# A change to a kernel

A Trainium2 kernel in raw Bass. Each change is traced through the code before it is run; then its result is given, and at the end why.

## The inputs

From the reference program:

~~~python
kernel_name = 'mk_recurrent_d1_jaxref_r8_1667d9'
~~~

The reference program's inputs, by name, type and shape:

~~~text
L0_attn_hidden_states: float32 [2, 1024, 256]
L0_attn_in_proj_w: float32 [1344, 256]
L0_attn_conv_w: float32 [768, 4]
L0_attn_conv_b: float32 [768]
L0_attn_dt_bias: float32 [64]
L0_attn_A_log: float32 [64]
L0_attn_D: float32 [64]
L0_attn_norm_w: float32 [512]
L0_attn_out_proj_w: float32 [256, 512]
L0_ffn_router_w: float32 [256, 8]
L0_ffn_gate_w: float32 [8, 256, 512]
L0_ffn_up_w: float32 [8, 256, 512]
L0_ffn_down_w: float32 [8, 512, 256]
~~~

## The kernel

This version passes the check below. Parts that the changes do not touch are left out, as marked.

~~~python
from contextlib import ExitStack
import concourse.bass as bass
import numpy as np
from concourse import mybir
FP32 = mybir.dt.float32
I32 = mybir.dt.int32
U32 = mybir.dt.uint32
ALU = mybir.AluOpType
ACT = mybir.ActivationFunctionType
AX = mybir.AxisListType
P = 128
BATCH, SEQ, DM = 2, 1024, 256
DIN, HEADS, HD, NST, KC = 512, 64, 8, 128, 4
EXPERTS, DFF = 8, 512
EPS = 1e-5
TOK = BATCH * SEQ
TILES = TOK // P
TB = SEQ // P
GT = 4
GROUPS = TILES // GT
GW = GT * P
QB = TB // GT
DK = DM // P
HB = DIN // P
XB = HB + 2
LEVELS = 7
PAIRS = LEVELS // 2
TOP, SUF = PAIRS, PAIRS + 1
XSLOTS = SUF + 1
RW_X = DIN + HEADS
WIDE = 3
KF = DFF // P
NT = TILES + EXPERTS - 1
WE = DK * DFF * 2 + KF * DM
RW = HEADS + EXPERTS
XW = DM + 2
FXN = 4
WSLOTS = 2
FIN = 3
LAST = FIN * GT
RING_A, RING_D = 3, 5
C_ID, C_SUM, C_ONE, C_TRI = 0, 1, XSLOTS + 1, XSLOTS + 2
C_MASK = C_TRI + 1
C_REACH = C_MASK + PAIRS + 1
N_CONST = C_REACH + 5
V_BIAS, V_ALOG, V_D = 0, HEADS, 2 * HEADS
LOG1P_DEGREE = 8
FACTORS = LOG1P_DEGREE // 2
def times(lev, bit):
    return [t for t in range(P) if (t >> lev) & 1 == bit]
def sources_of(lev):
    low = times(lev, 0)
    return low if lev < WIDE else sorted(low, key=lambda t: (t % (1 << lev), t))
# ... lines 54 to 70 left out
def log1p_factors():
    cheb = np.polynomial.chebyshev.Chebyshev.interpolate(
        lambda u: np.log1p(u) / u, LOG1P_DEGREE, domain=[0, 1])
    lead = cheb.convert(kind=np.polynomial.Polynomial, domain=[0, 1], window=[0, 1]).coef[-1]
    roots = [r for r in cheb.roots() if r.imag > 0]
    assert len(roots) == FACTORS and lead > 0
    return [(s ** 0.5, -s ** 0.5 * r.real, s * r.imag ** 2)
            for r, s in zip(roots, [lead] + [1.0] * (FACTORS - 1))]
BLOCKS = HB + XB
CUT = [0, 2, 5, 8]
CHUNKS = {"rank": (1, 0), "conv": (0, 1), "flush": (0, 0), "pair": (3, 0), "head": (1, 1), "norm": (0, 0),
          "sort": (0, 0), "mid": (0, PAIRS + 3), "turn": (1, 0), "tail": (1, 0),
          "tx": (1, 0), "gu": (0, 2), "dn": (1, 0), "fy": (0, 0),
          "sum": (0, 0), "rn": (0, 0), "bring": (0, 0), "scale": (0, 0), "load": (0, 0), "fin": (0, 0), "last": (0, 0)}
ORDER = [HB + HB, HB + HB + 1, *range(HB, 2 * HB), *range(HB)]
AHEAD = 3
SORT_AT = 2
UNITS = [0, 1, 2, 2, 1, 2, 2, 1, 2, 2, 2, 2, 2, 2, 2]
TAIL_STEPS = {("tail", LAST - 1): [("rn", 0, 0), ("bring", 0, 0), ("bring", 1, 0)],
              ("head", LAST + 2): [("bring", 2, 0), ("bring", 3, 0)],
              ("tail", LAST): [("bring", 4, 0), ("bring", 5, 0)],
              ("head", LAST + 3): [("bring", 6, 0)],
              ("tail", LAST + 1): [("rn", 1, 0), *(("scale", g, 0) for g in range(FIN)),
                                   *(("load", g, 0) for g in range(FIN + 1))],
              ("tail", LAST + 2): [("rn", 2, 0)],
              ("sum", LAST + 3): [*(("fin", g, 0) for g in range(FIN)), *(("last", LAST + c, 0) for c in range(FIN))],
              ("tail", LAST + 3): [("rn", 3, 0), ("last", LAST + FIN, 0)]}
RN_TILES = [(0, LAST), (LAST, LAST + 2), (LAST + 2, LAST + 3), (LAST + 3, LAST + 4)]
def expert_unit(k):
    steps = [("tx", 0, 0)] * (k == 0)
    if k > 1:
        steps.append(("fy", k - 2, 0))
    if k < NT:
        steps.append(("gu", k, 0))
    if k + 1 < NT:
        steps.append(("tx", k + 1, 0))
    if 0 < k <= NT:
        steps.append(("dn", k - 1, 0))
    return steps
def tile_steps(t):
    u, last = t % TB, t // TB == BATCH - 1
    cut = CUT + [BLOCKS]
    ahead, early = t + 1 < TILES, u + 1 < TB
    conv = []
    if u < GT or not last:
        blocks = ORDER[cut[u % GT]:cut[u % GT + 1]]
        conv = [("conv", t // GT + 1, i) for i in blocks] + [("flush", t // GT + 1, blocks[-1])]
    done = sum(UNITS[:t])
    units = [expert_unit(k) for k in range(done, min(done + (UNITS[t] if t < len(UNITS) else 0), NT + 2))]
    steps = []
    if ahead:
        steps.append(("head", t + 1, 0))
    steps += conv[:-1] * early + [("norm", t - 1, 0)] * (u > 0) + conv[-1:] * early
    if u % GT == SORT_AT and conv:
        steps.append(("sort", t // GT + 1, 0))
    if ahead:
        steps += [("pair", t + 1, 0)] * (u % 2)
    for unit in units[:1]:
        steps += unit
    if u > 0:
        steps.append(("sum", t - 1, 0))
    steps.append(("mid", t, 0))
    if ahead:
        steps.append(("turn", t + 1, 0))
    steps += conv * (not early)
    for unit in units[1:]:
        steps += unit
    steps += [("tail", t - 1, 0)] * (u > 0)
    if not early:
        steps += [("norm", t, 0), ("sum", t, 0), ("tail", t, 0)]
    return steps
def schedule():
    first = [("conv", 0, i) for i in ORDER]
    steps = first[:5] + [("sort", 0, 0), ("rank", 0, 0)] + first[5:9] + [("pair", 0, 0)] + first[9:] + [
        ("flush", 0, ORDER[-1]), ("head", 0, 0), ("turn", 0, 0)]
    for t in range(TILES):
        for step in tile_steps(t):
            steps += [step] + TAIL_STEPS.get(step[:2], [])
    out, place, a, d = [], {}, 3 * GROUPS, 0
    for kind, t, i in steps:
        place[kind, t, i] = (a, d)
        out.append((kind, t, i, a, d))
        a, d = a + CHUNKS[kind][0], d + CHUNKS[kind][1]
    return out, place, a, d
def mixer_moe_kernel(nc, x_in, w_main, w_dr, conv_c, head_v, norm_c, w_out, w_gate, w_up, w_down,
                     consts, out):
    STEPS, AT, A_END, D_END = schedule()
    FIRST = STEPS.index(("pair", 0, 0, *AT["pair", 0, 0]))
    A_P1 = 3 * GROUPS
    FACTOR = [tuple(float(v) for v in f) for f in log1p_factors()]
    x_dram = x_in.rearrange("(t p) d -> p t d", p=P)
    xs_dram = nc.dram_tensor("x_by_expert", [NT * P, XW], FP32).ap()
    xr_dram = nc.dram_tensor("source_rows", [TILES, P, RW_X], FP32).ap()
    g_dram = nc.dram_tensor("gate_rows", [TOK + 2, DM], FP32).ap()
    o_dram = nc.dram_tensor("mixer_rows", [TOK, DM], FP32).ap()
# ... lines 166 to 169 left out
    with ExitStack() as ctx:
        def sb(name, cols, dt=FP32):
            return ctx.enter_context(nc.sbuf_tensor(name, [P, cols], dt))
        def sem(name):
            return ctx.enter_context(nc.semaphore(name))
        CONST = sb("CONST", N_CONST * P)[:, :].rearrange("p (m t) -> p m t", m=N_CONST)
        W_MAIN = sb("W_MAIN", DK * 2 * (DIN + P))[:, :].rearrange("p (k n) -> p k n", k=DK)
        W_DR = sb("W_DR", DK * RW)[:, :].rearrange("p (k n) -> p k n", k=DK)
        CONVC = sb("CONVC", XB * 5)[:, :].rearrange("p (b j) -> p b j", j=5)
        HEADV = sb("HEADV", 3 * HEADS)
        DPART = sb("DPART", 1)
        NORMC = sb("NORMC", HB)
        W_OUT = sb("W_OUT", HB * DM)[:, :].rearrange("p (b n) -> p b n", b=HB)
        DT = sb("DT", TILES * HEADS)
        DA = sb("DA", TILES * HEADS)
        PROB = sb("PROB", TILES)
        POS = sb("POS", TILES, U32)
        EXPERT_OF = sb("EXPERT_OF", NT + 1, I32)
        MHALF = sb("MHALF", TILES)
        VARS = sb("VARS", TILES)
        RNORM = sb("RNORM", TILES)
        EPSB = sb("EPSB", 1)
        EA = sb("EA", HEADS)
        ZERO = sb("ZERO", XW)[:, :]
        ARENA_COLS = 44500
        ARENA = sb("ARENA", ARENA_COLS)
        place = [0]
        def part(cols):
            at = place[0]
            place[0] += cols
            assert place[0] <= ARENA_COLS, place[0]
            return ARENA[:, at:at + cols]
        XNT_FLAT = part(DK * TOK)
        XNT = XNT_FLAT.rearrange("p (k t) -> p k t", k=DK)
        HIST = part(XB * (KC - 1)).rearrange("p (b j) -> p b j", b=XB)
        CARRY = part(XB * (KC - 1)).rearrange("p (b j) -> p b j", b=XB)
        CTERM = part(XB * (KC - 1)).rearrange("p (b j) -> p b j", b=XB)
        XBC, GATE = [], []
# ... lines 208 to 213 left out
        WEXP = part(WSLOTS * WE).rearrange("p (e c) -> p e c", e=WSLOTS)
        FX = [part(XW) for _ in range(FXN)]
        FXT = [part(DM).rearrange("p (k t) -> p k t", k=DK) for _ in range(2)]
        FT = part(DFF)
        FH = [part(DFF) for _ in range(2)]
        TZ, OC = part(DM), part(DM)
        FY = [part(DM) for _ in range(2)]
        TOKENS = part(NT).bitcast(U32)
        PB = part(NT)
        rows_at = place[0]
        XS = [part(XSLOTS * RW_X).rearrange("p (l c) -> p l c", l=XSLOTS) for _ in range(2)]
        E = part(XSLOTS * P).rearrange("p (l c h) -> p l c h", l=XSLOTS, c=2)
        ETOT = [part(P).rearrange("p (c h) -> p c h", c=2) for _ in range(2)]
        E2 = [part(XSLOTS * HEADS).rearrange("p (l h) -> p l h", l=XSLOTS) for _ in range(2)]
        GM = [part((PAIRS + 1) * P).rearrange("p (l t) -> p l t", l=PAIRS + 1) for _ in range(2)]
        GD = [part(1) for _ in range(2)]
        GJUNK = part(P)
        BC_FLAT = part(2 * PAIRS * GW)
        BC = BC_FLAT.rearrange("p (w j c n) -> p w j c n", w=2, j=PAIRS, c=GT)
        W0 = [part(P) for _ in range(2)]
        ET = [part((LEVELS + 2) * 64) for _ in range(4)]
        ETS = [part(P) for _ in range(2)]
        DAR = [part(2 * HEADS) for _ in range(2)]
        Y = [part(DIN).rearrange("p (b t) -> p b t", b=HB) for _ in range(2)]
        SQ = part(DIN).rearrange("p (b t) -> p b t", b=HB)
        SQS = GJUNK
        S = part(DIN)
        S1 = part(DIN)
        BT = [part(P) for _ in range(2)]
        O_FLAT = part(GT * DM)
        O = [O_FLAT[:, i * DM:(i + 1) * DM] for i in range(GT)]
        ZERO1 = O_FLAT[:, 0:XW]
        SPP = part(GT * HEADS)
        SPQ = part(FACTORS * GT * HEADS).rearrange("p (f c) -> p f c", f=FACTORS)
        SPB = part(FACTORS)
        place[0] = conv_end
        X = part(TILES * XW).rearrange("p (t d) -> p t d", d=XW)
        XN = X
        STATS = part(TILES * 6).rearrange("p (t s) -> p t s", t=TILES)
        MV = part(TILES * 2).rearrange("p (t s) -> p t s", t=TILES)
        VE = part(TILES)
        RS = part(TILES)
        DTR = part(TILES * RW)
        TE = TILES * EXPERTS
        SIG, R1, R2, HOT, RANK, TOTS = (part(TE) for _ in range(6))
        CUM = [part(TE), part(TE)]
        IOTA, IOTAF = part(EXPERTS), part(EXPERTS)
        IOTAT, IOTATF = part(NT * EXPERTS), part(NT * EXPERTS)
        FIRST_OF = part(TILES)
        CNTI, CNTS = part(EXPERTS).bitcast(I32), part(EXPERTS).bitcast(I32)
        CNTF, BASE128 = part(EXPERTS), part(EXPERTS)
        ENDS = [part(EXPERTS), part(EXPERTS)]
        LE = part(NT * EXPERTS)
        EXF = part(NT)
        POSF = part(TILES)
        IOTAK = part(TILES)
        assert place[0] <= rows_at, place[0]
        def rows4(flat, n):
            return flat[:, n * GT * DM:(n + 1) * GT * DM].rearrange("p (t d) -> p t d", d=DM)
        ZX, ZO = ([rows4(flat, n) for n in range(FIN)] for flat in (XNT_FLAT, CONV0_FLAT))
        LX, LG = (rows4(flat, FIN) for flat in (XNT_FLAT, CONV0_FLAT))
        ZG = [rows4(CONV0_FLAT, FIN + 1), rows4(WEXP[:, 0, :], 0), rows4(WEXP[:, 1, :], 0)]
        BANKS = [ctx.enter_context(nc.psum_tensor(f"BANK{i}", [P, 512], FP32)) for i in range(RING_A + RING_D)]
        BA, BD = BANKS[:RING_A], BANKS[RING_A:]
        def sems(names):
            return [sem(n) for n in names.split()]
        a_written, a_moved, d_written, d_moved = sems("a_written a_moved d_written d_moved")
        dve_chain, sp_chain, spq_made, spb_made = sems("dve_chain sp_chain spq_made spb_made")
        x_loaded = [sem(f"x_loaded{g}") for g in range(GROUPS)]
        ident_in, taps_in, consts_in, w_loaded, iota_made, zero_made, slots_zeroed = sems(
            "ident_in taps_in consts_in w_loaded iota_made zero_made slots_zeroed")
        var_ready, rstd_ready, xn_ready = sems("var_ready rstd_ready xn_ready")
        abs_ready, u_ready, ea_ready, da_ready, sig_ready, hot_ready = sems(
            "abs_ready u_ready ea_ready da_ready sig_ready hot_ready")
        v_ready, routed, scattered, w_out_scaled, taps_halved = sems(
            "v_ready routed scattered w_out_scaled taps_halved")
# ... lines 290 to 305 left out
        SP_OPS = FACTORS + 1
        def ident():
            return CONST[:, C_ID, :]
        def bit(ap, lev, value):
            m = 1 << lev
            return ap.rearrange("p b (q o m) -> p b q o m", o=2, m=m)[:, :, :, value, :]
        OFF, NEW = PAIRS + 1, PAIRS + 2
        def bank_of_a(n):
            return BA[n % RING_A]
        def bank_of_d(n):
            return BD[n % RING_D]
        def a_of(kind, t, j=0):
            return AT[kind, t, 0][0] + j + 1
        def d_of(kind, t, j=0):
            return AT[kind, t, 0][1] + j + 1
        def conv_of(q, i):
            return AT["conv", q, i][1] + 1
        def before(q, i):
            n = ORDER.index(i)
            return None if n == 0 or (q > 0 and n in CUT) else ORDER[n - 1]
        def nth_acc(q, i):
            return q * XB + ORDER.index(i) + 1
        def nth_tanh(q, i):
            return q * BLOCKS + ORDER.index(i) + 1
        def cols_of(t):
            return slice((t % GT) * P, (t % GT + 1) * P)
        def heads_of(ap, t, n=1):
            return ap[:, t * HEADS:(t + n) * HEADS]
        def load_gate_up(k):
            slot = k % WSLOTS
            e = nc.sync.value_load(EXPERT_OF[0:1, k:k + 1], min_val=0, max_val=EXPERTS - 1)
            for at, w in ((0, w_gate), (DK * DFF, w_up)):
                nc.sync.dma_start(WEXP[:, slot, at:at + DK * DFF].rearrange("p (k n) -> p k n", k=DK).unsqueeze(1),
                                  w[bass.ds(e, 1)].rearrange("e (k p) n -> p e k n", p=P)).then_inc(wgu_in[slot], 16)
        def load_down(k):
            slot = k % WSLOTS
            e = nc.sync.value_load(EXPERT_OF[0:1, k:k + 1], min_val=0, max_val=EXPERTS - 1)
            nc.sync.dma_start(WEXP[:, slot, 2 * DK * DFF:].rearrange("p (k n) -> p k n", k=KF).unsqueeze(1),
                              w_down[bass.ds(e, 1)].rearrange("e (k p) n -> p e k n", p=P)).then_inc(wdn_in[slot], 16)
        def load_rows(k):
            nc.sync.dma_start(FX[k % FXN].unsqueeze(1), xs_tiles[:, k:k + 1, :]).then_inc(fx_loaded[k % FXN], 16)
        @block.sync
        def _(sp):
# ... lines 349 to 365 left out
            for par, unused in enumerate((ZERO, ZERO1)):
                n = (NT + 1 - par) // 2
                sp.dma_start(xs_tiles[:, par::2, :], unused.unsqueeze(1).to_broadcast([P, n, XW])).then_inc(slots_zeroed, 16)
            def sort_rows(t):
                par = t % 2
                sp.wait_ge(a_moved, a_of("head", t))
                sp.dma_start(xr_dram[t], XS[par][:, SUF, :]).then_inc(rows_out, 16)
                sp.wait_ge(rows_out, 16 * (t + 1))
                for j in range(PAIRS):
                    if t > 1:
                        sp.wait_ge(d_moved, d_of("mid", t - 2, 1 + j))
                    for half in range(2):
                        lev = 2 * j + half
                        rows = xr_dram[t].rearrange("(q o m) c -> q o m c", o=2, m=1 << lev)[:, 0, :, :]
                        if lev >= WIDE:
                            rows = rows.rearrange("q m c -> m q c")
                        sp.dma_start(XS[par][half * 64:half * 64 + 64, j, :], rows).then_inc(rows_in[par][j], 16)
            def store_fin(g):
                sp.wait_ge(fin_made, g + 1)
                sp.dma_start(out_dram[:, g * GT:(g + 1) * GT, :], ZX[g]).then_inc(z_stored, 16)
            def store_last(t):
                sp.wait_ge(last_made, t - LAST + 1)
                sp.dma_start(out_dram[:, t:t + 1, :], LX[:, t - LAST:t - LAST + 1, :]).then_inc(z_stored, 16)
            def sp_step(kind, t, i, a, d):
                if kind == "head":
                    sort_rows(t)
                if kind == "head" and t == 0:
                    sp.wait_ge(routed, 1)
                    sp.wait_ge(scattered, 16 * TILES)
                    for k in range(WSLOTS):
                        load_rows(k)
                if kind == "head" and t == 1:
                    for k in range(WSLOTS):
                        load_gate_up(k)
                        load_down(k)
                    for k in range(WSLOTS, FXN):
                        load_rows(k)
                if kind == "tail" and t < LAST:
                    sp.wait_ge(a_moved, a_of("tail", t))
                    sp.dma_start(o_tiles[:, t:t + 1, :], O[t % GT].unsqueeze(1)).then_inc(o_stored[t % 2], 16)
                if kind == "gu" and t + WSLOTS < NT:
                    sp.wait_ge(d_written, d_of("gu", t, 1))
                    load_gate_up(t + WSLOTS)
                if kind == "dn":
                    if t + WSLOTS < NT:
                        sp.wait_ge(a_written, a_of("dn", t))
                        load_down(t + WSLOTS)
                    if t + FXN < NT:
                        sp.wait_ge(d_moved, d_of("gu", t, 1))
                        load_rows(t + FXN)
                if kind == "bring" and t <= FIN:
                    if t == 0:
                        sp.wait_ge(d_written, conv_of(GROUPS - 1, ORDER[-1]))
                    rows = x_dram[:, t * GT:(t + 1) * GT, :]
                    sp.dma_start(LX if t == FIN else ZX[t], rows).then_inc(x_back[t], 16)
                if kind == "bring" and t > FIN:
                    g = t - FIN - 1
                    if g == 0:
                        sp.wait_ge(hg_ready, LAST)
                        for par in range(2):
                            sp.wait_ge(o_stored[par], 16 * (LAST // 2))
                    sp.dma_start(ZO[g], o_tiles[:, g * GT:(g + 1) * GT, :]).then_inc(o_back[g], 16)
                if kind == "load":
                    if t == 0:
                        for par in range(2):
                            sp.wait_ge(g_scattered[par], 16 * ((NT + 1 - par) // 2))
                    g = t
                    rows = g_tiles[:, g * GT:(g + 1) * GT, :]
                    sp.dma_start(LG if g == FIN else ZG[g], rows).then_inc(g_back[g], 16)
                if kind == "last" and t == LAST:
                    for g in range(FIN):
                        store_fin(g)
                if kind == "last":
                    if t > LAST:
                        store_last(t - 1)
# ... lines 441 to 445 left out
        def _(pool):
# ... lines 447 to 460 left out
            nc.gpsimd.iota(IOTAT.bitcast(I32).rearrange("p (t e) -> p t e", e=EXPERTS),
                           pattern=[[1, NT], [0, EXPERTS]], base=0, channel_multiplier=0).then_inc(iota_made, 1)
            pool.wait_ge(iota_made, 1)
            for g in range(GROUPS):
                pool.wait_ge(var_ready, g + 1)
                nc.gpsimd.tensor_tensor(out=RS[:, g * GT:(g + 1) * GT], in0=VE[:, g * GT:(g + 1) * GT],
                                        in1=MHALF[:, 0:GT], op=ALU.pow).then_inc(rstd_ready, 1)
            pool.wait_ge(routed, 1)
            pool.wait_ge(slots_zeroed, 32)
            pool.wait_ge(xn_ready, GROUPS)
            for t in range(TILES):
                pool.indirect_dma_start(
                    out=xs_dram, out_offset=bass.IndirectOffsetOnAxis(ap=POS[:, t:t + 1], axis=0),
                    in_=XN[:, t, :], in_offset=None).then_inc(scattered, 16)
            pool.wait_ge(da_ready, 1)
            def sources(t):
                par, first = t % 2, t - t % 2
                if t > 1:
                    pool.wait_ge(x_scaled, (t - 1) * XSLOTS)
                def scaled(rows, out_slot, in_slot):
                    nc.gpsimd.tensor_tensor(
                        out=XS[par][rows, out_slot, 0:DIN].rearrange("p (a h) -> p a h", a=HD),
                        in0=E2[par][rows, out_slot, :].unsqueeze(1).to_broadcast([rows.stop, HD, HEADS]),
                        in1=XS[par][rows, in_slot, 0:DIN].rearrange("p (a h) -> p a h", a=HD),
                        op=ALU.mult).then_inc(x_scaled, 1)
                pool.wait_ge(a_moved, a_of("pair", first, 1))
                nc.gpsimd.tensor_tensor(
                    out=E2[par][:, TOP:, :], in0=E[:, TOP:, par, :],
                    in1=heads_of(DT, t).unsqueeze(1).to_broadcast([P, 2, HEADS]), op=ALU.mult).then_inc(e2_ready, 1)
                pool.wait_ge(e2_ready, 4 * t + 1)
                pool.wait_ge(a_moved, a_of("head", t))
                if t > 1:
                    pool.wait_ge(d_moved, d_of("mid", t - 2))
                scaled(slice(0, 64), TOP, SUF)
                for j in range(PAIRS):
                    pool.wait_ge(rows_in[par][j], 32 * (t // 2 + 1))
                    nc.gpsimd.tensor_tensor(
                        out=E2[par][:, j, :], in0=E[:, j, par, :], in1=XS[par][:, j, DIN:],
                        op=ALU.mult).then_inc(e2_ready, 1)
                    pool.wait_ge(e2_ready, 4 * t + 2 + j)
                    scaled(slice(0, P), j, j)
                pool.wait_ge(x_scaled, t * XSLOTS + 1)
                scaled(slice(0, P), SUF, SUF)
            def carry(q):
                pool.wait_ge(acc_made, nth_acc(q - 1, ORDER[XB - 1]))
                if q > QB:
                    pool.wait_ge(taps_done, nth_acc(q - QB, ORDER[XB - 1]))
                for j in range(KC - 1):
                    n = KC - 1 - j
                    w = CONVC[:, :, j:j + 1].to_broadcast([P, XB, n])
                    to = CARRY if j == 0 else CTERM[:, :, 0:n]
                    if j > 1:
                        pool.wait_ge(carry_chain, q // QB * 5 + 2 * j - 1)
                    nc.gpsimd.tensor_tensor(out=to, in0=HIST[:, :, j:], in1=w, op=ALU.mult).then_inc(carry_chain, 1)
                    if j > 0:
                        pool.wait_ge(carry_chain, q // QB * 5 + 2 * j)
                        nc.gpsimd.tensor_tensor(out=CARRY[:, :, 0:n], in0=CARRY[:, :, 0:n], in1=to, op=ALU.add).then_inc(carry_chain, 1)
            def pool_step(kind, t, i, a, d):
                par = t % 2
                if kind == "head" and t == 0:
                    sources(0)
                if kind == "pair" and t == 0:
                    carry(1)
                if kind == "mid" and t % TB == TB - 1 and t + 1 < TILES:
                    carry(t // GT + 2)
                if kind == "fy":
                    pool.wait_ge(token_kept, t + 1)
                    pool.wait_ge(fy_made, t + 1)
                    pool.indirect_dma_start(
                        out=g_dram, out_offset=bass.IndirectOffsetOnAxis(ap=TOKENS[:, t:t + 1], axis=0),
                        in_=FY[par], in_offset=None).then_inc(g_scattered[par], 16)
                if kind == "rn":
                    lo, hi = RN_TILES[t]
                    pool.wait_ge(a_moved, a_of("tail", hi - 1))
                    nc.gpsimd.tensor_tensor(out=RNORM[:, lo:hi], in0=VARS[:, lo:hi], in1=MHALF[:, lo:hi],
                                            op=ALU.pow).then_inc(rn_ready, 1)
                if kind == "mid":
                    q, u = t // GT, t % TB
                    pool.wait_ge(a_moved, a_of("turn", t))
                    if t > 1:
                        pool.wait_ge(a_moved, a_of("tail", t - 2))
                    nc.gpsimd.tensor_tensor(
                        out=Y[par], in0=XBC[q % 2][:, 0:HB, cols_of(t)],
                        in1=ETS[par].unsqueeze(1).to_broadcast([P, HB, P]), op=ALU.mult).then_inc(y0_ready, 1)
                    if t > 0:
                        pool.wait_ge(d_moved, d_of("mid", t - 1, NEW))
                    if u == 0:
                        zero = ZERO[:, 0:DM].unsqueeze(1).to_broadcast([P, DIN // DM, DM])
# ... lines 549 to 560 left out
        def _(act):
            def conv_copy(q, i):
                blk, bank = i - HB, bank_of_d(AT["conv", q, i][1])
                act.wait_ge(d_written, conv_of(q, i))
                ins = nc.scalar.activation(XBC[q % 2][:, blk, :], bank[:, :], ACT.Identity,
                                           scale=CONVC[:, blk, KC - 1:KC], bias=CONVC[:, blk, KC:KC + 1])
                if q % QB == 0:
                    ins = nc.scalar.activation(HIST[:, blk, :], bank[:, GW - (KC - 1):GW], ACT.Copy)
                ins.then_inc(acc_made, 1)
# ... lines 570 to 591 left out
            def conv_tanh(q, i):
                blk, bank = i - HB, bank_of_d(AT["conv", q, i][1])
                act.wait_ge(taps_done, nth_acc(q, i))
                nc.scalar.activation(bank[:, :], XBC[q % 2][:, blk, :], ACT.Tanh).then_inc(tanh_done, 1)
            def softplus_squares(g):
                if g > 0:
                    act.wait_ge(sp_chain, (g - 1) * SP_OPS + FACTORS)
                for f in range(FACTORS):
                    ins = nc.scalar.activation(SPQ[:, f, :], heads_of(DA, g * GT, GT), ACT.Square,
                                               scale=FACTOR[f][0], bias=SPB[:, f:f + 1])
                ins.then_inc(spq_made, 1)
# ... lines 603 to 635 left out
                    def spread(columns, source):
                        for c in range(2):
                            for r in range(2):
                                ins = nc.scalar.activation(ET[(t + c) % 4][r * HEADS:(r + 1) * HEADS, columns],
                                                           source[c * HEADS:(c + 1) * HEADS, :], ACT.Exp)
                        ins.then_inc(a_moved, 1)
# ... lines 642 to 726 left out
            ins.then_inc(w_out_scaled, 1)
            act.wait_ge(v_ready, 1)
            nc.scalar.activation(DA[:, :], DT[:, :], ACT.Abs).then_inc(abs_ready, 1)
            act.wait_ge(abs_ready, 1)
            nc.scalar.activation(DA[:, :], DA[:, :], ACT.Exp, scale=-1.0).then_inc(u_ready, 1)
# ... lines 732 to 737 left out
        def _(pe):
            pe.wait_ge(ident_in, 16 * 2)
            def bank_a(n):
                pe.wait_ge(a_moved, n - RING_A + 1)
                return bank_of_a(n)
            def bank_d(n):
                if n >= RING_D:
                    pe.wait_ge(d_moved, n - RING_D + 1)
                return bank_of_d(n)
            def pe_step(kind, t, i, a, d):
                par, q, u = t % 2, t // GT, t % TB
                if kind == "rank":
                    bank = bank_a(a)
                    pe.wait_ge(hot_ready, 1)
                    nc.tensor.matmul(bank[:, 0:TE], lhsT=CONST[:, C_TRI, :], rhs=HOT, start=True, stop=True)
                    nc.tensor.matmul(bank[:, TE:2 * TE], lhsT=CONST[:, C_ONE, :], rhs=HOT, start=True,
                                     stop=True).then_inc(a_written, 1)
                if kind == "conv":
                    bank = bank_d(d)
                    for k in range(DK):
                        ins = nc.tensor.matmul(
                            bank[:, :], lhsT=W_MAIN[:, k, i * P:(i + 1) * P],
                            rhs=XNT[:, k, t * GW:(t + 1) * GW], start=(k == 0), stop=(k == DK - 1))
                    ins.then_inc(d_written, 1)
                if kind == "pair":
                    pe.wait_ge(da_ready, t // 2 + 1)
                    da = DAR[t // 2 % 2]
                    def sums(bank, at, stationary, moving, cols):
                        return nc.tensor.matmul(bank[:, at:at + cols], lhsT=stationary, rhs=moving, start=True, stop=True)
                    bank = bank_a(a)
                    for slot in range(4):
                        ins = sums(bank, slot * P, CONST[:, C_SUM + slot, :], da, P)
                    ins.then_inc(a_written, 1)
                    bank = bank_a(a + 1)
                    sums(bank, 0, CONST[:, C_SUM + SUF, :], da, P)
                    sums(bank, P, CONST[:, C_ONE, :], da, P)
                    sums(bank, 2 * P, da, CONST[:, C_REACH + 4, 0:64], 64).then_inc(a_written, 1)
                    sums(bank_a(a + 2), 0, da, CONST[:, C_REACH:C_REACH + 4, :].rearrange("p m t -> p (m t)"),
                         4 * P).then_inc(a_written, 1)
                if kind == "head":
                    pe.wait_ge(d_moved, conv_of(q, ORDER[XB - 1]))
                    pe.wait_ge(bc_sorted, q + 1)
                    bank = bank_d(d)
# ... lines 781 to 855 left out
                if kind == "dn":
# ... lines 857 to 860 left out
                    for j in range(KF):
                        at = 2 * DK * DFF + j * DM
                        ins = nc.tensor.matmul(bank[:, 0:DM], lhsT=FH[par][:, j * P:(j + 1) * P],
                                               rhs=WEXP[:, slot, at:at + DM], start=(j == 0), stop=(j == KF - 1))
                    ins.then_inc(a_written, 1)
            for g in range(GROUPS):
                pe.wait_ge(xn_ready, g + 1)
                for h in range(2):
                    if g > 0:
                        pe.wait_ge(a_moved, g * 3 + h - 2)
                    for c in range(2):
                        for k in range(DK):
                            ins = nc.tensor.transpose(BA[h][:, c * DM + k * P:c * DM + (k + 1) * P],
                                                      XN[:, g * GT + 2 * h + c, k * P:(k + 1) * P], ident())
                    ins.then_inc(a_written, 1)
                pe.wait_ge(a_moved, g * 3 + 2)
                for c in range(GT):
                    for k in range(DK):
                        at = (g * GT + c) * P
                        ins = nc.tensor.matmul(BA[2][:, c * RW:(c + 1) * RW], lhsT=XNT[:, k, at:at + P],
                                               rhs=W_DR[:, k, :], start=(k == 0), stop=(k == DK - 1))
                ins.then_inc(a_written, 1)
                if g == 1:
                    pe.wait_ge(w_loaded, 16)
                if g > 0:
                    pe_step(*STEPS[g - 1])
            for s in STEPS[AHEAD:5]:
                pe_step(*s)
            pe.wait_ge(consts_in, 16 * 6)
            for s in STEPS[5:]:
                pe_step(*s)
        @block.vector
        def _(dve):
            chain = [0]
            def link(ins):
                chain[0] += 1
                ins.then_inc(dve_chain, 1)
                dve.wait_ge(dve_chain, chain[0])
            def tt(out, a, b, op):
                return nc.vector.tensor_tensor(out=out, in0=a, in1=b, op=op)
            def variances(g):
# ... lines 902 to 923 left out
            def by_expert(ap):
                return ap.rearrange("p (t e) -> p t e", e=EXPERTS)
            def over_tiles(ap):
                return ap.unsqueeze(1).to_broadcast([P, TILES, EXPERTS])
            def over_experts(ap):
                return ap.unsqueeze(2).to_broadcast([P, TILES, EXPERTS])
            def softplus(g, k):
                dt, u = heads_of(DT, g * GT, GT), heads_of(DA, g * GT, GT)
                if k == 0:
                    dve.wait_ge(spq_made, g + 1)
                else:
                    dve.wait_ge(sp_chain, g * SP_OPS + k)
                if k < FACTORS:
                    ins = nc.vector.scalar_tensor_tensor(out=SPP, in0=SPQ[:, k, :], scalar=FACTOR[k][2],
                                                         in1=u if k == 0 else SPP, op0=ALU.add, op1=ALU.mult)
                else:
                    ins = nc.vector.scalar_tensor_tensor(out=dt, in0=dt, scalar=0.0, in1=SPP, op0=ALU.max, op1=ALU.add)
                ins.then_inc(sp_chain, 1)
            def rates(n):
                dve.wait_ge(sp_chain, (n // 2 + 1) * SP_OPS)
                tt(DAR[n % 2].rearrange("p (c h) -> p c h", c=2), heads_of(DT, 2 * n, 2).rearrange("p (c h) -> p c h", c=2),
                   EA[:, :].unsqueeze(1).to_broadcast([P, 2, HEADS]), ALU.mult).then_inc(da_ready, 1)
            def first_softplus(n):
                if n == 0:
                    dve.wait_ge(ea_ready, 2)
                if n < SP_OPS:
                    softplus(0, n)
                elif n < SP_OPS + 2:
                    rates(n - SP_OPS)
# ... lines 953 to 970 left out
            def conv_silu(q, i):
                bank = bank_of_d(AT["conv", q, i][1])
                dve.wait_ge(tanh_done, nth_tanh(q, i))
                if i < HB:
                    half, other, to = GATE[q % 2][:, i, :], bank[:, :], GATE[q % 2][:, i, :]
                else:
                    half, other, to = bank[:, :], XBC[q % 2][:, i - HB, :], XBC[q % 2][:, i - HB, :]
                nc.vector.scalar_tensor_tensor(out=to, in0=half, scalar=1.0, in1=other,
                                               op0=ALU.add, op1=ALU.mult).then_inc(d_moved, 1)
            def dve_step(kind, t, i, a, d):
# ... lines 981 to 999 left out
                if kind == "mid":
                    dve.wait_ge(a_moved, a_of("turn", t))
                    def z_of(c):
                        n = P if c else 64
                        return bank_of_d(d + c)[:, 0:HB * n].rearrange("p (b n) -> p b n", b=HB)
                    def scale(c):
                        dve.wait_ge(d_written, d + c + 1)
                        z, at = z_of(c), (c - 1) * P if c else (LEVELS - 1) * 64
                        n = z.shape[2]
                        tt(z, z, ET[t % 4][:, at:at + n].unsqueeze(1).to_broadcast([P, HB, n]),
                           ALU.mult).then_inc(p_chain, 1)
# ... lines 1011 to 1023 left out
                    def extra(k):
                        later = t // GT + 1
                        if later < GROUPS:
                            if t % GT == 0:
                                softplus(later, k)
                            if t % 2 == 1 and k == SP_OPS - 1:
                                rates(2 * later + t % GT // 2)
                    P_TILE = PAIRS + 2
# ... lines 1032 to 1075 left out
                if kind == "fy":
# ... lines 1077 to 1079 left out
                    nc.vector.scalar_tensor_tensor(out=FY[par], in0=TZ, scalar=1.0, in1=OC,
                                                   op0=ALU.add, op1=ALU.mult).then_inc(fy_made, 1)
                if kind == "fin":
                    dve.wait_ge(o_scaled, t + 1)
                    dve.wait_ge(g_back[t], 16)
                    dve.wait_ge(x_back[t], 16)
                    tt(ZG[t], ZO[t], ZG[t], ALU.mult).then_inc(fin_chain, 1)
                    dve.wait_ge(fin_chain, t + 1)
                    tt(ZX[t], ZX[t], ZG[t], ALU.add).then_inc(fin_made, 1)
                if kind == "last":
                    c = t - LAST
# ... lines 1091 to 1095 left out
                    dve.wait_ge(last_chain, c + 1)
                    tt(LX[:, c, :], LX[:, c, :], LG[:, c, :], ALU.add).then_inc(last_made, 1)
            dve.wait_ge(taps_in, 16)
            nc.vector.tensor_scalar(CONVC, CONVC, 0.5, None, ALU.mult).then_inc(taps_halved, 1)
            dve.wait_ge(iota_made, 1)
            nc.vector.tensor_copy(XN[:, :, DM:DM + 1], IOTAK.bitcast(I32).unsqueeze(2))
            link(nc.vector.tensor_copy(IOTAF, IOTA.bitcast(I32)))
            link(nc.vector.tensor_copy(IOTATF, IOTAT.bitcast(I32)))
            for s in STEPS[:AHEAD]:
                dve_step(*s)
            dve.wait_ge(sig_ready, 1)
            link(nc.vector.tensor_scalar_add(SIG, SIG, 1.0))
            link(nc.vector.reciprocal(SIG, SIG))
            link(nc.vector.reduce_max(PROB[:, :], by_expert(SIG), AX.X))
            nc.vector.tensor_scalar(XN[:, :, DM + 1:XW], PROB[:, :].unsqueeze(2), 0.25, None, ALU.mult)
            link(tt(by_expert(R1), by_expert(SIG), over_experts(PROB[:, :]), ALU.is_equal))
            link(tt(by_expert(R2), by_expert(R1), over_tiles(IOTAF), ALU.mult))
            link(nc.vector.tensor_reduce(FIRST_OF, by_expert(R2), AX.X, ALU.min))
            tt(by_expert(HOT), over_tiles(IOTAF), over_experts(FIRST_OF), ALU.is_equal).then_inc(hot_ready, 1)
            dve.wait_ge(a_moved, A_P1)
            dve.wait_ge(consts_in, 16 * 6)
            by_head = DTR.rearrange("p (t c) -> p t c", c=RW)[:, :, 0:HEADS]
            tt(DT[:, :].rearrange("p (t h) -> p t h", h=HEADS), by_head,
               HEADV[:, V_BIAS:V_BIAS + HEADS].unsqueeze(1).to_broadcast([P, TILES, HEADS]), ALU.add).then_inc(v_ready, 1)
            dve_step(*STEPS[AHEAD])
            rank = AT["rank", 0, 0][0]
            dve.wait_ge(a_written, rank + 1)
            nc.vector.tensor_copy(RANK, bank_of_a(rank)[:, 0:TE])
            nc.vector.tensor_copy(TOTS, bank_of_a(rank)[:, TE:2 * TE])
            nc.vector.tensor_copy(CUM[0], bank_of_a(rank)[:, TE:2 * TE]).then_inc(a_moved, 1)
            dve.wait_ge(a_moved, rank + 1)
            src, step = 0, 1
            while step < TILES:
                n = step * EXPERTS
                nc.vector.tensor_copy(CUM[1 - src][:, 0:n], CUM[src][:, 0:n])
                link(tt(CUM[1 - src][:, n:], CUM[src][:, n:], CUM[src][:, 0:TE - n], ALU.add))
                src, step = 1 - src, step * 2
# ... lines 1133 to 1149 left out
            link(tt(R1, RANK, CUM[src], ALU.add))
            link(tt(R1, R1, TOTS, ALU.subtract))
            link(tt(by_expert(R1), by_expert(R1), over_tiles(BASE128), ALU.add))
            link(tt(R1, R1, HOT, ALU.mult))
            link(nc.vector.reduce_sum(POSF, by_expert(R1), AX.X))
            nc.vector.tensor_copy(POS[:, :], POSF).then_inc(routed, 1)
            for n, s in enumerate(STEPS[AHEAD + 1:]):
                dve_step(*s)
                if 2 < n < 7:
                    first_softplus(2 * (n - 3))
                    first_softplus(2 * (n - 3) + 1)
def kernel(**inputs):
    import concourse.bacc as bacc
    from concourse.bass_utils import run_bass_kernel_spmd
    def get(name):
        return np.ascontiguousarray(inputs[name])
    def by_p(a):
        return a.reshape(HEADS, HD, *a.shape[1:]).swapaxes(0, 1).reshape(a.shape)
    w_in = get("L0_attn_in_proj_w")
    gate, x, bc, dt = w_in[:DIN], w_in[DIN:2 * DIN], w_in[2 * DIN:2 * DIN + 2 * NST], w_in[2 * DIN + 2 * NST:]
    conv = np.concatenate([get("L0_attn_conv_w"), get("L0_attn_conv_b")[:, None]], axis=1)
    conv = np.concatenate([by_p(conv[:DIN]), conv[DIN:]])
    arrays = {
        "x": get("L0_attn_hidden_states").reshape(TOK, DM),
        "w_main": np.concatenate([by_p(gate), by_p(x), bc]).T,
        "w_dr": np.concatenate([dt.T, get("L0_ffn_router_w")], axis=1),
        "conv_c": conv.reshape(XB, P, KC + 1).transpose(1, 0, 2).reshape(P, XB * (KC + 1)),
        "head_v": np.concatenate([get("L0_attn_dt_bias"), get("L0_attn_A_log"), get("L0_attn_D")])[None],
        "norm_c": by_p(get("L0_attn_norm_w")).reshape(HB, P).T,
        "w_out": by_p(get("L0_attn_out_proj_w").T),
        "w_gate": get("L0_ffn_gate_w"),
        "w_up": get("L0_ffn_up_w"),
        "w_down": get("L0_ffn_down_w"),
        "consts": constant_matrices().reshape(P, N_CONST * P),
    }
    arrays = {n: np.ascontiguousarray(a) for n, a in arrays.items()}
    nc = bacc.Bacc("TRN2", target_bir_lowering=False, num_devices=1)
    args = [nc.dram_tensor(f"in_{n}", a.shape, FP32, kind="ExternalInput").ap() for n, a in arrays.items()]
    out = nc.dram_tensor("out_0_dram", [TOK, DM], FP32, kind="ExternalOutput").ap()
    mixer_moe_kernel(nc, *args, out)
    r = run_bass_kernel_spmd(nc, [{f"in_{n}": a for n, a in arrays.items()}], core_ids=[0])
    return r.results[0]["out_0_dram"].reshape(BATCH, SEQ, DM)
~~~

## The check

Each version is built for the chip and then run in the instruction-level simulator with its race detector on. The run must end, and the outputs must be finite and agree with the reference within bounds. A version can fail by a data race, a semaphore race, a deadlock, NaN or inf, wrong values, a read of memory that it has not written, or a refusal by the build. The simulator fills memory that was never written with NaN and refuses most reads of bytes that still belong to an earlier tile.

## Change 1, to the kernel above

~~~diff
--- before.py
+++ after.py
@@ -78,15 +78,17 @@
             for r, s in zip(roots, [lead] + [1.0] * (FACTORS - 1))]
 BLOCKS = HB + XB
 CUT = [0, 2, 5, 8]
-CHUNKS = {"rank": (1, 0), "conv": (0, 1), "flush": (0, 0), "pair": (3, 0), "head": (1, 1), "norm": (0, 0),
+CHUNKS = {"rank": (1, 0), "conv": (0, 1), "flush": (0, 0), "pair": (3, 0), "head": (1, 1), "norm": (0, 0), "scatter": (0, 0),
           "sort": (0, 0), "mid": (0, PAIRS + 3), "turn": (1, 0), "tail": (1, 0),
           "tx": (1, 0), "gu": (0, 2), "dn": (1, 0), "fy": (0, 0),
           "sum": (0, 0), "rn": (0, 0), "bring": (0, 0), "scale": (0, 0), "load": (0, 0), "fin": (0, 0), "last": (0, 0)}
 ORDER = [HB + HB, HB + HB + 1, *range(HB, 2 * HB), *range(HB)]
 AHEAD = 3
 SORT_AT = 2
-UNITS = [0, 1, 2, 2, 1, 2, 2, 1, 2, 2, 2, 2, 2, 2, 2]
-TAIL_STEPS = {("tail", LAST - 1): [("rn", 0, 0), ("bring", 0, 0), ("bring", 1, 0)],
+UNITS = [0, 0, 0] + [2] * 11 + [3]
+SCATTERS = [6, 5, 5]
+TAIL_STEPS = {**{("mid", t): [("scatter", t, 0)] for t in range(len(SCATTERS))},
+              ("tail", LAST - 1): [("rn", 0, 0), ("bring", 0, 0), ("bring", 1, 0)],
               ("head", LAST + 2): [("bring", 2, 0), ("bring", 3, 0)],
               ("tail", LAST): [("bring", 4, 0), ("bring", 5, 0)],
               ("head", LAST + 3): [("bring", 6, 0)],
@@ -141,8 +143,8 @@
     return steps
 def schedule():
     first = [("conv", 0, i) for i in ORDER]
-    steps = first[:5] + [("sort", 0, 0), ("rank", 0, 0)] + first[5:9] + [("pair", 0, 0)] + first[9:] + [
-        ("flush", 0, ORDER[-1]), ("head", 0, 0), ("turn", 0, 0)]
+    steps = first[:5] + [("sort", 0, 0)] + first[5:9] + [("pair", 0, 0)] + first[9:] + [
+        ("flush", 0, ORDER[-1]), ("head", 0, 0), ("rank", 0, 0), ("turn", 0, 0)]
     for t in range(TILES):
         for step in tile_steps(t):
             steps += [step] + TAIL_STEPS.get(step[:2], [])
@@ -156,6 +158,7 @@
                      consts, out):
     STEPS, AT, A_END, D_END = schedule()
     FIRST = STEPS.index(("pair", 0, 0, *AT["pair", 0, 0]))
+    RANK_AT = STEPS.index(("rank", 0, 0, *AT["rank", 0, 0]))
     A_P1 = 3 * GROUPS
     FACTOR = [tuple(float(v) for v in f) for f in log1p_factors()]
     x_dram = x_in.rearrange("(t p) d -> p t d", p=P)
@@ -389,13 +392,11 @@
             def sp_step(kind, t, i, a, d):
                 if kind == "head":
                     sort_rows(t)
-                if kind == "head" and t == 0:
+                if kind == "scatter" and t == len(SCATTERS) - 1:
                     sp.wait_ge(routed, 1)
                     sp.wait_ge(scattered, 16 * TILES)
                     for k in range(WSLOTS):
                         load_rows(k)
-                if kind == "head" and t == 1:
-                    for k in range(WSLOTS):
                         load_gate_up(k)
                         load_down(k)
                     for k in range(WSLOTS, FXN):
@@ -465,13 +466,15 @@
                 pool.wait_ge(var_ready, g + 1)
                 nc.gpsimd.tensor_tensor(out=RS[:, g * GT:(g + 1) * GT], in0=VE[:, g * GT:(g + 1) * GT],
                                         in1=MHALF[:, 0:GT], op=ALU.pow).then_inc(rstd_ready, 1)
-            pool.wait_ge(routed, 1)
-            pool.wait_ge(slots_zeroed, 32)
-            pool.wait_ge(xn_ready, GROUPS)
-            for t in range(TILES):
-                pool.indirect_dma_start(
-                    out=xs_dram, out_offset=bass.IndirectOffsetOnAxis(ap=POS[:, t:t + 1], axis=0),
-                    in_=XN[:, t, :], in_offset=None).then_inc(scattered, 16)
+            def scatter(part):
+                if part == 0:
+                    pool.wait_ge(routed, 1)
+                    pool.wait_ge(slots_zeroed, 32)
+                    pool.wait_ge(xn_ready, GROUPS)
+                for t in range(sum(SCATTERS[:part]), sum(SCATTERS[:part + 1])):
+                    pool.indirect_dma_start(
+                        out=xs_dram, out_offset=bass.IndirectOffsetOnAxis(ap=POS[:, t:t + 1], axis=0),
+                        in_=XN[:, t, :], in_offset=None).then_inc(scattered, 16)
             pool.wait_ge(da_ready, 1)
             def sources(t):
                 par, first = t % 2, t - t % 2
@@ -519,6 +522,8 @@
                 par = t % 2
                 if kind == "head" and t == 0:
                     sources(0)
+                if kind == "scatter":
+                    scatter(t)
                 if kind == "pair" and t == 0:
                     carry(1)
                 if kind == "mid" and t % TB == TB - 1 and t + 1 < TILES:
@@ -884,10 +889,10 @@
                     pe.wait_ge(w_loaded, 16)
                 if g > 0:
                     pe_step(*STEPS[g - 1])
-            for s in STEPS[AHEAD:5]:
+            for s in STEPS[AHEAD:FIRST]:
                 pe_step(*s)
             pe.wait_ge(consts_in, 16 * 6)
-            for s in STEPS[5:]:
+            for s in STEPS[FIRST:]:
                 pe_step(*s)
         @block.vector
         def _(dve):
@@ -1103,6 +1108,17 @@
             link(nc.vector.tensor_copy(IOTATF, IOTAT.bitcast(I32)))
             for s in STEPS[:AHEAD]:
                 dve_step(*s)
+            dve.wait_ge(a_moved, A_P1)
+            dve.wait_ge(consts_in, 16 * 6)
+            by_head = DTR.rearrange("p (t c) -> p t c", c=RW)[:, :, 0:HEADS]
+            tt(DT[:, :].rearrange("p (t h) -> p t h", h=HEADS), by_head,
+               HEADV[:, V_BIAS:V_BIAS + HEADS].unsqueeze(1).to_broadcast([P, TILES, HEADS]), ALU.add).then_inc(v_ready, 1)
+            dve_step(*STEPS[AHEAD])
+            for n, s in enumerate(STEPS[AHEAD + 1:RANK_AT]):
+                dve_step(*s)
+                if n > 1:
+                    first_softplus(2 * (n - 2))
+                    first_softplus(2 * (n - 2) + 1)
             dve.wait_ge(sig_ready, 1)
             link(nc.vector.tensor_scalar_add(SIG, SIG, 1.0))
             link(nc.vector.reciprocal(SIG, SIG))
@@ -1112,12 +1128,6 @@
             link(tt(by_expert(R2), by_expert(R1), over_tiles(IOTAF), ALU.mult))
             link(nc.vector.tensor_reduce(FIRST_OF, by_expert(R2), AX.X, ALU.min))
             tt(by_expert(HOT), over_tiles(IOTAF), over_experts(FIRST_OF), ALU.is_equal).then_inc(hot_ready, 1)
-            dve.wait_ge(a_moved, A_P1)
-            dve.wait_ge(consts_in, 16 * 6)
-            by_head = DTR.rearrange("p (t c) -> p t c", c=RW)[:, :, 0:HEADS]
-            tt(DT[:, :].rearrange("p (t h) -> p t h", h=HEADS), by_head,
-               HEADV[:, V_BIAS:V_BIAS + HEADS].unsqueeze(1).to_broadcast([P, TILES, HEADS]), ALU.add).then_inc(v_ready, 1)
-            dve_step(*STEPS[AHEAD])
             rank = AT["rank", 0, 0][0]
             dve.wait_ge(a_written, rank + 1)
             nc.vector.tensor_copy(RANK, bank_of_a(rank)[:, 0:TE])
@@ -1153,11 +1163,8 @@
             link(tt(R1, R1, HOT, ALU.mult))
             link(nc.vector.reduce_sum(POSF, by_expert(R1), AX.X))
             nc.vector.tensor_copy(POS[:, :], POSF).then_inc(routed, 1)
-            for n, s in enumerate(STEPS[AHEAD + 1:]):
+            for s in STEPS[RANK_AT + 1:]:
                 dve_step(*s)
-                if 2 < n < 7:
-                    first_softplus(2 * (n - 3))
-                    first_softplus(2 * (n - 3) + 1)
 def kernel(**inputs):
     import concourse.bacc as bacc
     from concourse.bass_utils import run_bass_kernel_spmd
~~~

### Trace

1. The diff, in order.
 - CHUNKS gains "scatter": (0, 0). UNITS becomes three 0s, eleven 2s and a 3. SCATTERS = [6, 5, 5]. TAIL_STEPS adds a scatter step after mid 0, 1 and 2.
 - schedule() moves "rank" from after the first sort to between head 0 and turn 0. This renumbers the A ring and `a_moved`/`a_written`. RANK_AT is new.
 - Sync: FX, gate/up and down loads move to scatter 2.
 - Pool: the 16 indirect DMAs become scatter(part), with the waits on `routed`, `slots_zeroed` and `xn_ready` in part 0.
 - PE: the `consts_in` wait moves to FIRST.
 - Vector: the DT bias add and steps up to RANK_AT, with the first softplus, now precede the SIG/HOT block. The rank block stays after it, followed by STEPS[RANK_AT + 1:].

2. Numbers. HB = 4, XB = 6, BLOCKS = 10. New steps: 0-4 conv, 5 sort, 6-9 conv, 10 pair, 11 conv, 12 flush, 13 head, 14 rank, 15 turn. FIRST = 10 and RANK_AT = 14. With a starting at 12, pair takes 12, 13, 14, head 15, rank 16, turn 17. Previously rank took 12, pair 13-15, head 16, turn 17.

3. UNITS. The new sum is 22 + 3 = 25 = NT + 2, with NT = 16 + 8 - 1 = 23. The old sum was also 25. Tile 14 has done = 22 and runs units 22, 23 and 24. The last two come before ("tail", 13), so fy 22 is issued before the load steps. SCATTERS sums to 16, and its parts cover tiles 0-5, 6-10 and 11-15. Closed.

4. Does the first softplus reach pair in time? The loop enumerates steps 4-13. At n = 2 (step 6) it runs ops 0, 1; at n = 3 ops 2, 3; at n = 4 op 4 and rates(0); at n = 5 (step 9) rates(1). SP_OPS = 5. Pair is n = 6, so `pe.wait_ge(da_ready, t // 2 + 1)` needs 1 and gets it. `v_ready` is raised before, so the Abs, Exp and squares on ScalarE can start. The calls beyond 6 do nothing.

5. Are PE steps 6-9 safe before `consts_in`? They are conv, reading W_MAIN and XNT; `w_loaded` is waited on at g == 1. Pair and rank, which read CONST, are at 10 and 14, after the wait. Closed.

6. Can the expert loads overwrite XN or the routing scratch? X has 16 * 258 = 4128 columns and the routing parts follow, from conv_end. Sync waits on `routed` and then `scattered` at 256 before any FX or WEXP load. EXPERT_OF is outside ARENA, and unit 0 first runs at tile 3, after scatter 2. The conv_end line is left out, but these waits cover the moved loads.

7. Is there a cycle around scatter? Pool issues scatter 0 after its own mid 0. `routed` comes from Vector before mid 0, and the rank chain needs no Pool result beyond iota. Sync has already issued head 3's rows when it waits at scatter 2. No cycle appears in the printed lines.

8. A moved wait: `slots_zeroed` used to precede sources(0) on Pool, and now follows mid 0. The zeroing DMA reads ZERO1, which is the start of O_FLAT, written by tail 0. Is O[0] still ordered after that read? Pool's mid 1 follows scatter 0, and tail 0 follows mid 1 in step order, but whether tail 0 needs Pool's mid 1 lies in left-out lines. Left open.

9. The ring. PE rank calls bank_a(16): `pe.wait_ge(a_moved, n - RING_A + 1)` asks for 14. Bank 16 % 3 = 1, last used by chunk 13, whose move is the 14th. Turn, bank_a(17), asks for 15 and uses bank 2, last used by chunk 14. Bank contents are consistent if the moves count in chunk order.

10. Do they? `a_moved` is one counter with two incrementing engines. ScalarE has `ins.then_inc(a_moved, 1)` in spread; Vector has `nc.vector.tensor_copy(CUM[0], ...).then_inc(a_moved, 1)` for rank. Before the change, rank's move was the 13th. Every pair matmul waited on `da_ready`, raised by rates, which Vector issued after rank's `dve.wait_ge(a_moved, rank + 1)`. So no pair move could precede rank's.

11. After the change that link runs the other way: `da_ready` is raised before rank. Rank's move waits for `a_written` 17, meaning that PE has finished its rank matmuls. Behind that stand `hot_ready` and `a_moved` >= 14. Nothing printed orders it after the moves of chunk 14 (to 15) and chunk 15 (to 16). PE finishing a chunk's matmul does not mean ScalarE has copied it: engines synchronise only through semaphores, as the Trainium skill's architecture page states.

12. First trip: moves 1-15 done, with ScalarE still on head. PE runs rank, `a_written` reaches 17, and Vector's copy increments. Rank's move then gives 16 without head's move. Sync's `sp.wait_ge(a_moved, a_of("head", t))` is 15 + 1 = 16, and so is Pool's in sources(0). Both can be met by rank's increment instead of head's, before XS[0][:, SUF, :] is filled.

13. The other side: turn's move against rank's. PE turn needs only `a_moved` 15 from the ring, so it does not wait for Vector's rank copies. Turn's mover can add 1 once `a_written` is 18. Then 12 + 3 + 1 + 1 = 17 can be reached by pair, head and turn, and `dve.wait_ge(a_moved, rank + 1)`, 17, passes without Vector's own CUM[0] increment. Vector's mid waits on a_of("turn", 0) = 18 after its `link` waits have shown its own CUM[0] copy complete, so that wait is sound.

14. Could unseen lines order them? The head branch of dve_step and the turn and head branches of act_step and pe_step are left out. A wait in Vector's head on ScalarE's head move would close step 12. Step 13 would also need turn to wait on Vector after rank, and the printed Vector code raises only `a_moved` and `routed` there. The diff adds no such wait on ScalarE or in PE's turn.

15. Weighing. The counts, units, loads and softplus order hold. The fault expected first is the shared `a_moved` counter: rank's Vector increment is unordered with ScalarE's head and turn increments, so waits at 16 and 17 can be met by different ones. Stale XS data or the O_FLAT question would follow from missing orders too, but the semaphore race stands nearer. The forecast is a semaphore race, with a hidden wait as the remaining doubt.

Verdict before the run: it fails with a semaphore race (chance of passing: 27 in 100).

### Result

The version failed with a semaphore race.

~~~text
SemaphoreRace: DVE (I-4756) increments semaphore 101:a_moved from 16 to 17 and is not ordered after SP (I-70)'s wait for it >= 16, which can be met by Activation (I-1808) (incremented it to 16) and also by this update: on hardware the wait may pass after either.
~~~

## Trying a fix

Step 12 found it: SP's wait for 16 is `a_of("head", 0)`, I-1808 is a ScalarE move, and I-4756 is rank's CUM[0] copy. Rank must follow 16 moves; turn must follow rank's 17th (step 13). Step 8's moved `slots_zeroed` wait returns ahead of `sources(0)`.

~~~diff
--- before.py
+++ after.py
@@ -470,5 +470,4 @@
                 if part == 0:
                     pool.wait_ge(routed, 1)
-                    pool.wait_ge(slots_zeroed, 32)
                     pool.wait_ge(xn_ready, GROUPS)
                 for t in range(sum(SCATTERS[:part]), sum(SCATTERS[:part + 1])):
@@ -476,4 +475,5 @@
                         out=xs_dram, out_offset=bass.IndirectOffsetOnAxis(ap=POS[:, t:t + 1], axis=0),
                         in_=XN[:, t, :], in_offset=None).then_inc(scattered, 16)
+            pool.wait_ge(slots_zeroed, 32)
             pool.wait_ge(da_ready, 1)
             def sources(t):
@@ -758,4 +758,5 @@
                     nc.tensor.matmul(bank[:, TE:2 * TE], lhsT=CONST[:, C_ONE, :], rhs=HOT, start=True,
                                      stop=True).then_inc(a_written, 1)
+                    pe.wait_ge(a_moved, a + 1)
                 if kind == "conv":
                     bank = bank_d(d)
@@ -1131,4 +1132,5 @@
             rank = AT["rank", 0, 0][0]
             dve.wait_ge(a_written, rank + 1)
+            dve.wait_ge(a_moved, rank)
             nc.vector.tensor_copy(RANK, bank_of_a(rank)[:, 0:TE])
             nc.vector.tensor_copy(TOTS, bank_of_a(rank)[:, TE:2 * TE])
~~~

Vector now adds rank's 17th move only after 16 moves, and PE starts turn only after 17, so the increments come in chunk order. PE has finished head by then, so no cycle shows. The early `slots_zeroed` wait stands before `sources(0)`, as it did in the passing version. The remaining risk is an order in left-out lines that the late `routed` wait used to supply, in the delayed scatters or expert units. A pass is likelier than not. Chance of passing: 72 in 100.

The patched version passed the check.

The run confirms the patch, which was not run on a chip: it cures the race by ordering the moves head, rank, turn. That turn's move follows its PE chunk rests on left-out lines. PE's turn can no longer overlap Vector's rank copies. A PE wait for `a` before rank's matmuls would also order head's move. Moving `slots_zeroed`, never tested alone, answers a doubt about left-out lines and is not proven necessary.

## Why change 1 failed

The rule behind the message: an update that a wait did not count, and that can meet it, races when it is ordered neither after the wait nor after the increments that the wait counted. Before the change, Vector's wait for `A_P1` and the late `da_ready` kept rank's move in its place.

A chip could be harmed (not run): the architecture page orders engines only by semaphores, so Sync could send `XS[par][:, SUF, :]` before head's move.

The trace in hindsight. The forecast was right. Step 12 decided it, and the wait that it names is the one in the message.

Step 14 says "the printed Vector code raises only `a_moved` and `routed` there"; the `link` calls in that block also raise `dve_chain`. It also counts the head branch of `pe_step` as left out, though its first lines, with the waits on `d_moved` and `bc_sorted`, are printed; they name no wait on head's move. Step 7 says that the rank chain "needs no Pool result beyond iota"; Pool also makes `RS` and raises `rstd_ready`, very likely for the normalised rows behind the router logits, though the lines that use them are left out. Pool issues these before its steps, so they add no cycle. Steps 8, 13 and 14 rested partly on left-out lines. The first result settles step 14's doubt for the wait at 16: no hidden wait closed step 12. It does not name step 13's wait for 17, likely a second instance; the patched version orders both. The first result does not settle the O_FLAT question of step 8 either, and the patched version restores the early `slots_zeroed` wait.

To carry over. When a step moves and its increment changes place on a counting semaphore that several engines raise, check for each wait on it that every increment which the wait does not count is ordered after the wait or after the increments that it counts.
